# A change to a kernel

A Trainium2 kernel in Tile for eight cores. Each change is traced through the code before it is run; then its result is given, and at the end why.

## The inputs

From the reference program:

~~~python
kernel_name = 'mk_conv_preact_d2_conv_nhwc768_00b6f5'
~~~

The reference program's inputs, by name, type and shape, before any split over the cores:

~~~text
x: bfloat16 [4, 32, 32, 768]
L0_conv_Wq: bfloat16 [768, 768]
L0_conv_bq: bfloat16 [768]
L0_conv_Wk: bfloat16 [768, 768]
L0_conv_bk: bfloat16 [768]
L0_conv_Wv: bfloat16 [768, 768]
L0_conv_bv: bfloat16 [768]
L0_conv_Wp: bfloat16 [768, 768]
L0_conv_bp: bfloat16 [768]
L0_conv_rel_h: bfloat16 [63, 64]
L0_conv_rel_w: bfloat16 [63, 64]
L1_conv_w_qkv: bfloat16 [2304, 768]
L1_conv_b_qkv: bfloat16 [2304]
L1_conv_w_pool_q: bfloat16 [3, 3, 1, 64]
L1_conv_w_pool_k: bfloat16 [3, 3, 1, 64]
L1_conv_w_pool_v: bfloat16 [3, 3, 1, 64]
L1_conv_g_q: bfloat16 [64]
L1_conv_b_q: bfloat16 [64]
L1_conv_g_k: bfloat16 [64]
L1_conv_b_k: bfloat16 [64]
L1_conv_g_v: bfloat16 [64]
L1_conv_b_v: bfloat16 [64]
L1_conv_rel_pos_h: bfloat16 [127, 64]
L1_conv_rel_pos_w: bfloat16 [127, 64]
L1_conv_w_proj: bfloat16 [768, 768]
L1_conv_b_proj: bfloat16 [768]
~~~

## The kernel

This version passes the check below. Parts that the changes do not touch are left out, as marked.

~~~python
import numpy as np
import ml_dtypes
import concourse.tile as tile
from concourse import bass, mybir
from concourse.libnrt import (
    PhysicalAddress,
    TRN2_NUM_CORES_PER_NODE,
    get_dma_mask_from_physical,
    logical_to_physical_core_id,
)
from concourse.kernels.custom_comms.operand import DstId, remote_transfer
BF = mybir.dt.bfloat16
F32 = mybir.dt.float32
ACT = mybir.ActivationFunctionType
ALU = mybir.AluOpType
AX = mybir.AxisListType
POOL = mybir.EngineType.Pool
SP = mybir.EngineType.SP
NODE = TRN2_NUM_CORES_PER_NODE
C = 768
NCT = 6
TOK = 1024
NPAIR = 3
EPS = 1e-5
SAFE = (1e-20, 1e20)
CHUNKS = ([(0, 512), (512, 256), (768, 128), (896, 128)], [(0, 384), (384, 256), (640, 128), (768, 128), (896, 128)])
BANKS = {"s": 3, "o": 2, "cv": 3}
PIECES = [[3, 3], [3, 3], [3, 3], [4, 2]]
def input_shard_spec():
    b = ("core_a", "core_b")
    return {
        "x": (b, None, None, None),
        "L0_conv_Wq": (None, "hbm"),
        "L0_conv_Wk": (None, "hbm"),
        "L0_conv_Wv": (None, "hbm"),
        "L0_conv_bq": ("hbm",),
        "L0_conv_bk": ("hbm",),
        "L0_conv_bv": ("hbm",),
        "L0_conv_Wp": ("hbm", None),
        "L1_conv_w_proj": ("hbm", None),
        "L1_conv_b_proj": ("hbm",),
    }
def _constants():
    bf = ml_dtypes.bfloat16
    ident = np.eye(128, dtype=np.float32).astype(bf)
    anti = np.zeros((128, 64), np.float32)
    for j in range(63):
        anti[j, 62 - j] = 1.0
    t = np.arange(TOK)
    oh = np.zeros((64, TOK), np.float32)
    oh[t // 32, t] = 1.0
    oh[32 + t % 32, t] = 1.0
    g = np.arange(384) // 24
    gm = (g[:, None] == g[None, :]).astype(np.float32)
    gm = np.ascontiguousarray(gm.reshape(3, 128, 3, 128).transpose(1, 0, 2, 3))
    cen = np.tile(np.eye(64, dtype=np.float32) - 1.0 / 64.0, (2, 1))
    return ident, anti.astype(bf), oh.astype(bf), gm.astype(bf), cen.astype(np.float32)
def _peer(arm, rank):
    log = arm.logical
    pd = logical_to_physical_core_id(log - log % 8 + rank, 0, trn_type="TRN2")
    pa = PhysicalAddress.from_phys(pd)
    return DstId(rid=pa.rid, pnc=pa.pnc), get_dma_mask_from_physical(arm.pa.phys, pd)
def _arrivals(arm):
    phys = [logical_to_physical_core_id(arm.logical + r, 0, trn_type="TRN2") for r in range(8)]
    return sum(bin(get_dma_mask_from_physical(p, phys[0])).count("1") for p in phys)
def kernel(tc, ins, outs):
    nc = tc.nc
    out = outs[0]
    pid = nc.partition_id()
    unsafe = _pass(tc, ins, out, pid % 2, False)
    with tc.If(unsafe > 0):
        _pass(tc, ins, out, pid % 2, True)
def _pass(tc, ins, out, hf, true_max):
    nc = tc.nc
    mm = nc.tensor.matmul
    act = nc.scalar.activation
    vec = nc.vector
    tg = "t" if true_max else "f"
    ident_np, anti_np, oh_np, gm_np, cen_np = _constants()
    with (
        tc.sbuf_pool(name="const", bufs=1) as cp,
        tc.sbuf_pool(name="work", bufs=1) as wp,
        tc.sbuf_pool(name="rot", bufs=2) as rp,
        tc.psum_pool(name="ps", bufs=1) as psp,
    ):
        def bank(tag, shape, dt=F32, name=None):
            return psp.tile(shape, dt, name=name or tag, tag=tag, bufs=BANKS[tag])
        nc.scalar.preload_act_table_set("natural_log_exp_and_others")
        epst = cp.tile([128, 1], F32, name="epst")
        vec.memset(epst[:], EPS)
        xv = ins["x"][:].rearrange("b h w c -> (b h w) c").rearrange("(t p) c -> p t c", p=128)
        xtok = wp.tile([128, 8, C], BF, name="xtok", tag="xn")
        ident = cp.tile([128, 128], BF, name="ident")
        nc.sync.dma_start(out=ident[:], in_=nc.inline_tensor(ident_np, name=tg + "c_ident")[:])
        for i in range(4):
            nc.sync.dma_start(out=xtok[:, 2 * i:2 * i + 2, :], in_=xv[:, 2 * i:2 * i + 2, :])
        gm = cp.tile([128, 3, 3, 128], BF, name="gm")
        nc.sync.dma_start(out=gm[:], in_=nc.inline_tensor(gm_np, name=tg + "c_gm")[:])
        ones = cp.tile([128, 1], BF, name="ones")
        vec.memset(ones[:], 1.0)
        w0 = {}
        for k in ("q", "k", "v"):
            w0[k] = wp.tile([128, NCT, 384], BF, name="w0" + k, tag="w0" + k)
        def load0(k):
            nc.sync.dma_start(out=w0[k][:], in_=ins["L0_conv_W" + k][:].rearrange("(t p) n -> p t n", p=128))
        def small(name, eng, src, cols, pat, **kw):
            raw = cp.tile([128, cols], BF, name=name)
            eng.dma_start(out=raw[:], in_=src.rearrange(pat, **kw))
            return raw
        anti = cp.tile([128, 64], BF, name="anti")
        nc.sync.dma_start(out=anti[:], in_=nc.inline_tensor(anti_np, name=tg + "c_anti")[:])
        def rel_raw(name, eng, src):
            r = cp.tile([63, 2, 64], BF, name=name)
            for j in range(2):
                eng.dma_start(out=r[:, j, :], in_=src[0:63, :])
            return r
        rels = {"h0": rel_raw("relh0", nc.sync, ins["L0_conv_rel_h"][:]), "w0": rel_raw("relw0", nc.sync, ins["L0_conv_rel_w"][:])}
        load0("q")
        bq0 = small("bq0", nc.sync, ins["L0_conv_bq"][:], 3, "(t p) -> p t", p=128)
        bk0 = small("bk0", nc.sync, ins["L0_conv_bk"][:], 3, "(t p) -> p t", p=128)
        load0("k")
        QA = wp.tile([128, 6, TOK], BF, name="QA")
        KA = wp.tile([128, 6, TOK], BF, name="KA")
        oh = nc.inline_tensor(oh_np, name=tg + "c_oh")
        for h in range(2):
            sl = slice(64, 128) if h % 2 == 0 else slice(0, 64)
            nc.sync.dma_start(out=KA[sl, h::2, :], in_=oh[:].unsqueeze(1).to_broadcast([64, 3, TOK]))
        load0("v")
        bv0 = small("bv0", nc.sync, ins["L0_conv_bv"][:], 3, "(t p) -> p t", p=128)
        bp0 = small("bp0", nc.sync, ins["L0_conv_bp"][:], 6, "(t p) -> p t", p=128)
        wp0 = wp.tile([128, NPAIR, C], BF, name="wp0")
        nc.sync.dma_start(out=wp0[:], in_=ins["L0_conv_Wp"][:].rearrange("(t p) n -> p t n", p=128))
        wq1r = wp.tile([128, 3, 3, C], BF, name="wq1r", tag="A")
        for t in range(3):
            nc.sync.dma_start(
                out=wq1r[:, t],
                in_=ins["L1_conv_w_qkv"][bass.ds(hf * 384 + t * 768, 384), :].rearrange("(a p) c -> p a c", p=128),
            )
        wp1r = wp.tile([128, 3, 2, 384], BF, name="wp1r", tag="B")
        for j, off in enumerate((hf * 384, 384 - hf * 384)):
            nc.sync.dma_start(
                out=wp1r[:, :, j, :],
                in_=ins["L1_conv_w_proj"][:, bass.ds(off, 384)].rearrange("(a p) c -> p a c", p=128),
            )
        rels["h1"] = rel_raw("relh1", nc.gpsimd, ins["L1_conv_rel_pos_h"][:])
        rels["w1"] = rel_raw("relw1", nc.gpsimd, ins["L1_conv_rel_pos_w"][:])
        bp1 = small("bp1", nc.gpsimd, ins["L1_conv_b_proj"][:], 3, "(t p) -> p t", p=128)
        b1 = []
        for t, nm in enumerate("qkv"):
            raw = cp.tile([128, 6], BF, name="b1" + nm)
            for j in range(2):
                nc.gpsimd.dma_start(out=raw[64 * j:64 * j + 64, :],
                                  in_=ins["L1_conv_b_qkv"][bass.ds(hf * 384 + t * 768, 384)].rearrange("(a p) -> p a", p=64))
            b1.append(raw)
        def vec64(name):
            raw = cp.tile([128, 1], BF, name=name)
            for j in range(2):
                nc.gpsimd.dma_start(out=raw[64 * j:64 * j + 64, :], in_=ins[name][:].rearrange("(p o) -> p o", o=1))
            return raw
        gq, gk, gv = (vec64("L1_conv_g_" + k) for k in "qkv")
        lbq, lbk, lbv = (vec64("L1_conv_b_" + k) for k in "qkv")
        cen = cp.tile([128, 64], F32, name="cen")
        nc.gpsimd.dma_start(out=cen[:], in_=nc.inline_tensor(cen_np, name=tg + "c_cen")[:])
        D = cp.tile([128, 3, 3, 128], BF, name="D")
        DS = cp.tile([128, 3, 2, 2, 64], BF, name="DS")
        nc.gpsimd.memset(DS[:], 0.0)
        lo, hi = slice(0, 64), slice(64, 128)
        wcs = []
        for t, k in enumerate("qkv"):
            raw = cp.tile([128, 9], BF, name="wc" + k)
            for j in range(2):
                nc.gpsimd.dma_start(
                    out=raw[64 * j:64 * j + 64, :],
                    in_=ins["L1_conv_w_pool_" + k][:].rearrange("a b o c -> c (a b o)"),
                )
            wcs.append(raw)
        tabs = {}
        for k in ("h0", "w0", "h1", "w1"):
            tabs[k] = cp.tile([128, 160], BF, name="tab" + k)
            vec.memset(tabs[k][:], 0.0)
        V0 = wp.tile([128, 8, 6, 65], BF, name="V0")
        nc.gpsimd.memset(V0[:, :, :, 64:65], 1.0)
        gqf, gkf = (cp.tile([128, 1], F32, name=n) for n in ("gqf", "gkf"))
        def conv_weights():
            nc.gpsimd.tensor_copy(gqf[:], gq[:])
            nc.gpsimd.tensor_copy(gkf[:], gk[:])
            for t in range(3):
                f = wcs[t]
                for dy in range(3):
                    for src, dst, dx in ((lo, lo, 1), (hi, lo, 2), (lo, hi, 0), (hi, hi, 1)):
                        nc.gpsimd.tensor_scalar_mul(D[src, t, dy, dst], cen[src, :], f[src, 3 * dy + dx:3 * dy + dx + 1])
                    for cd, dx in ((0, 2), (1, 0)):
                        src = hi if dy == 1 else lo
                        nc.gpsimd.tensor_scalar_mul(DS[src, t, cd, dy // 2, :], cen[src, :], f[src, 3 * dy + dx:3 * dy + dx + 1])
        flip = [0]
        def evac_bias(o, i, b):
            flip[0] ^= 1
            if flip[0]:
                vec.tensor_scalar(o, i, b, None, ALU.add)
            else:
                act(o, i, ACT.Identity, bias=b, scale=1.0)
        def evac(o, i, on_act=None):
            flip[0] ^= 1
            if flip[0] if on_act is None else not on_act:
                vec.tensor_copy(o, i)
            else:
                act(o, i, ACT.Copy)
        def build_table(name, raw, base):
            tab = tabs[name]
            ps = bank("cv", [128, 64], F32, "tps")
            behind(mm(ps[:, 0:63], raw[:].rearrange("p a d -> p (a d)"), anti[0:63, 0:63], start=True, stop=True), anchor[0])
            act(tab[0:64, base + 64:base + 127], ps[0:64, 0:63], ACT.Copy, scale=8.0)
            act(tab[64:128, base:base + 63], ps[64:128, 0:63], ACT.Copy, scale=8.0)
            return tab
        def relative(QP, th, tw):
            RH = rp.tile([128, NPAIR, TOK], BF, name="RH", tag="P", bufs=3)
            RW = rp.tile([128, NPAIR, TOK], BF, name="RW", tag="P", bufs=3)
            QV = QP[:].rearrange("p h (a b) -> p h a b", b=32)
            for g0 in range(0, 32, 5):
                n = min(5, 32 - g0)
                ph = bank("s", [128, 5, NPAIR, 32], F32, "relh")
                for i in range(n):
# ... lines 223 to 226 left out
                for i in range(n):
                    s = 31 - (g0 + i)
                    mm(pw[:, i], tw[:, s:s + 128], QV[:, :, :, g0 + i], start=True, stop=True)
                evac(RW[:].rearrange("p h (a b) -> p b h a", b=32)[:, g0:g0 + n], pw[:, 0:n])
            nc.sync.dma_start(out=QA[64:96, 0::2, :], in_=RH[64:96])
            nc.sync.dma_start(out=QA[96:128, 0::2, :], in_=RW[96:128])
            nc.sync.dma_start(out=QA[0:32, 1::2, :], in_=RH[0:32])
            nc.sync.dma_start(out=QA[32:64, 1::2, :], in_=RW[32:64])
        def split_pair(eng, dst, src, p, sl):
            eng.tensor_copy(dst[0:64, 2 * p, sl], src[0:64])
            eng.tensor_copy(dst[64:128, 2 * p + 1, sl], src[64:128])
        def inv_sqrt(v):
            act(v, v, ACT.Ln, bias=epst[:], scale=1.0)
            return act(v, v, ACT.Exp, scale=-0.5)
        anchor = [None]
        def gn_coeffs(sums, n):
            sp = rp.tile([128, 2, 3, 2, 2], BF, name="gsp", tag="gsp")
            vec.tensor_copy(sp[:, 0], sums)
            vec.tensor_tensor(sp[:, 1], sums, sp[:, 0], ALU.subtract)
            ps = bank("cv", [128, 3, 2, 2], F32, "gps")
            for s in range(3):
                ts = [(t, k) for t in range(3) if abs(t - s) <= 1 for k in range(2)]
                for i, (t, k) in enumerate(ts):
                    m = mm(ps[:, s], gm[:, t, s, :], sp[:, k, t], start=i == 0, stop=i == len(ts) - 1)
            ps = ps[:].rearrange("p s a v -> p (s a) v")
            anchor[0] = m
            ng = rp.tile([128, NCT], F32, name="ng", tag="ng")
            vec.tensor_scalar(ng[:], ps[:, :, 0], -1.0 / n, None, ALU.mult)
            sq = rp.tile([128, NCT], F32, name="gsq", tag="gsq")
            vec.tensor_tensor(sq[:], ng[:], ng[:], ALU.mult)
            r = rp.tile([128, NCT], F32, name="gr", tag="gr")
            vec.scalar_tensor_tensor(r[:], ps[:, :, 1], 1.0 / n, sq[:], ALU.mult, ALU.subtract)
            vec.tensor_scalar(r[:], r[:], 0.0, None, ALU.max)
            inv_sqrt(r[:])
            return r, ng
        def normalise(dst, src, r, ng, sl):
            nmr = rp.tile([128, NCT], F32, name="gnmr", tag="gnmr")
            for ct in range(NCT):
                if ct == 1:
                    vec.tensor_tensor(nmr[:], ng[:], r[:], ALU.mult)
                k = ct % 3 * 2 + ct // 3
                if ct % 3 == 2:
                    act(dst[:, ct, sl], src[:, ct, sl], ACT.Identity, bias=nmr[:, k:k + 1], scale=r[:, k:k + 1])
                else:
                    vec.tensor_scalar(dst[:, ct, sl], src[:, ct, sl], ng[:, k:k + 1], r[:, k:k + 1], ALU.add, ALU.mult)
        turned = [None]
        rall = cp.tile([128, 2, 6, 8], F32, name="rall")
        def attention(L, V, fill, finish, keys):
            OT = wp.tile([128, NPAIR * TOK], BF, name=f"OT{L}", tag="OT")
            order = [(c, h) for c in range(len(CHUNKS[L])) for h in range(6)]
            P = {}
            O = {}
            def scores(i):
                c, h = order[i]
                t0, n = CHUNKS[L][c]
                P[i] = rp.tile([128, 8, n], BF, name="P", tag="P", bufs=3)
# ... lines 283 to 285 left out
                def block(k0):
                    s = bank("s", [128, per, n], F32, "S")
                    for j in range(per):
                        mm(s[:, j], keys(h, k0 + j), QA[:, h, t0:t0 + n], start=True, stop=True)
                    act(P[i][:, k0:k0 + per, :], s[:], ACT.Exp, scale=0.125)
                return [lambda k0=k0: block(k0) for k0 in range(0, 8, per)]
            def shifted_scores(p, h, t0, n):
                for q0 in range(0, n, 128):
# ... lines 294 to 296 left out
                    m = rp.tile([128, 2], F32, name="m", tag="m")
# ... lines 298 to 301 left out
                    e = rp.tile([128, 8, 128], BF, name="e", tag="kp")
# ... lines 303 to 308 left out
            def values(i):
# ... lines 310 to 312 left out
                if h % 2 == 0:
                    O[c, h // 2] = rp.tile([128, nq, 2, 64], BF, name="O", tag="O", bufs=2)
                o = O[c, h // 2]
                box = []
                def av(qt):
                    if not box:
                        box.append(bank("o", [128, nq, 65], F32, "po"))
                    for kt in range(8):
                        mm(box[0][:, qt], P[i][:, kt, qt * 128:(qt + 1) * 128], V[:, kt, h, :], start=kt == 0, stop=kt == 7)
                def norm():
                    po = box[0]
                    r = rall[:, L, h, t0 // 128:t0 // 128 + nq]
                    vec.reciprocal(r, po[:, :, 64])
                    vec.tensor_tensor(o[:, :, h % 2, :], po[:, :, 0:64], r.unsqueeze(2).to_broadcast([128, nq, 64]), ALU.mult)
                def last():
                    av(nq - 1)
                    norm()
                return [lambda qt=qt: av(qt) for qt in range(nq - 1)] + [last]
            def turn(i):
                c, h = order[i]
                t0, n = CHUNKS[L][c]
                o, p = O[c, h // 2], h // 2
                pt = bank("o" if L == 1 and c == 0 else "cv", [128, n], BF, "pt")
                for qt in range(n // 128):
                    nc.tensor.transpose(pt[:, qt * 128:(qt + 1) * 128], o[:, qt].rearrange("p a d -> p (a d)"), ident[:])
                dst = OT[:, NPAIR * t0 + p * n:NPAIR * t0 + (p + 1) * n]
                if L == 0:
                    turned[0] = vec.tensor_scalar(dst, pt[:], bv0[:, p:p + 1], None, ALU.add)
                else:
                    turned[0] = vec.scalar_tensor_tensor(dst, pt[:], gv[:], QR[:, p, t0:t0 + n], ALU.mult, ALU.add)
            queue = {}
            def merge(i, first, blocks):
                for f in first:
                    f()
# ... lines 347 to 356 left out
            def after(i):
                c, h = order[i]
                s = i + 1 if h == 5 else i + 2
                if h % 2 == 1:
                    queue.setdefault(s, []).append(lambda: turn(i))
                if h == 5:
                    for d, fs in finish(OT, c).items():
                        queue.setdefault(s + d, []).extend(fs)
# ... lines 365 to 394 left out
        def behind(later, earlier):
            tc.add_manual_dep(later.ins, earlier.ins.name,
                              mybir.DependencyInfo(mybir.DependencyClass.NoSync, mybir.DependencyReason.DATA), reason="order")
        def warm(src, n, cols, anchor=None):
            w = bank("cv", [128, 512], F32, "warm")
            for _ in range(n):
                m = mm(w[:, 0:cols], src[:, 0:128], src[:, 0:cols], start=True, stop=True)
                if anchor is not None:
                    behind(m, anchor)
                anchor = m
        xT = wp.tile([128, NCT, TOK], BF, name="xT")
        wsrc = cp.tile([128, 512], BF, name="wsrc")
        vec.memset(wsrc[:], 0.0)
        warm(wsrc, 5, 512)
        def turn_x(tt, anchor=None):
            pt = bank("s", [128, NCT, 128], BF, "xt")
            for ct in range(NCT):
                t = nc.tensor.transpose(pt[:, ct], xtok[:, tt, ct * 128:(ct + 1) * 128], ident[:])
                if anchor is not None:
                    behind(t, anchor)
            evac(xT[:, :, tt * 128:(tt + 1) * 128], pt[:], on_act=True)
        gsum = bank("cv", [128, 3, 2, 2, 8], F32, "gsum")
        for g in range(4):
            xs = rp.tile([128, 2, C], BF, name="xs", tag="P", bufs=3)
            for j in range(2):
                tt = 2 * g + j
                vec.tensor_tensor(xs[:, j], xtok[:, tt], xtok[:, tt], ALU.mult)
                if g < 3:
                    turn_x(tt)
                for k, src in enumerate((xtok[:, tt], xs[:, j])):
                    for ct in range(NCT):
                        m = mm(gsum[:, ct % 3, ct // 3, k, tt:tt + 1], src[:, ct * 128:(ct + 1) * 128], ones[:], start=True, stop=True)
        sums = rp.tile([128, 3, 2, 2], F32, name="sums", tag="sums")
        vec.tensor_reduce(sums[:], gsum[:], AX.X, ALU.add)
        for tt in (6, 7):
            turn_x(tt, m)
        g0 = gn_coeffs(sums[:], 24.0 * TOK)
        xn = wp.tile([128, NCT, TOK], BF, name="xn0", tag="xn")
        for c in range(2):
            normalise(xn, xT, *g0, slice(c * 512, (c + 1) * 512))
            if c == 0:
                th0 = build_table("h0", rels["h0"], 0)
                tw0 = build_table("w0", rels["w0"], 32)
                warm(wsrc, 3, 512, anchor[0])
        def project(tag, w, cols, x, c):
            ps = bank(tag, [128, 512], F32, "pj0")
            for ct in range(NCT):
                mm(ps[:], w[:, ct, cols], x[:, ct, c * 512:(c + 1) * 512], start=ct == 0, stop=ct == NCT - 1)
            return ps
        QP0 = wp.tile([128, NPAIR, TOK], BF, name="QP0", tag="QP")
        for c in range(2):
# ... lines 446 to 450 left out
        def key0(p, c):
            sl = slice(c * 512, (c + 1) * 512)
            ps = project("cv", w0["k"], slice(p * 128, (p + 1) * 128), xn, c)
            kp = rp.tile([128, 512], BF, name="kp", tag="kp")
            evac_bias(kp[:], ps[:], bk0[:, p:p + 1])
            split_pair(vec, KA, kp[:], p, sl)
        def val0(tt):
            ps = bank("cv", [128, 384], F32, "pv")
            for ct in range(NCT):
                mm(ps[:], xn[:, ct, tt * 128:(tt + 1) * 128], w0["v"][:, ct, :], start=ct == 0, stop=ct == NCT - 1)
            vec.tensor_copy(V0[:, tt, :, 0:64], ps[:].rearrange("p (h d) -> p h d", d=64))
        relative(QP0, th0, tw0)
# ... lines 463 to 466 left out
        def bias_x():
            for ct in range(NCT):
                vec.tensor_scalar(xT[:, ct], xT[:, ct], bp0[:, ct:ct + 1], None, ALU.add)
        wq1T = wp.tile([128, NCT, 1152], BF, name="wq1T")
        wp1T = wp.tile([128, NCT, 384], BF, name="wp1T")
        def tr_wq(t, ct2, on_act, anchor):
            pt = bank("cv", [128, 2, 384], BF, "wt")
            for j in range(2):
                for a in range(3):
                    m = nc.tensor.transpose(pt[:, j, a * 128:(a + 1) * 128], wq1r[:, t, a, (ct2 + j) * 128:(ct2 + j + 1) * 128], ident[:])
                    if anchor is not None:
                        behind(m, anchor)
            evac(wq1T[:, ct2:ct2 + 2, t * 384:(t + 1) * 384], pt[:], on_act=on_act)
        def tr_wp(ct2, on_act):
            pt = bank("cv", [128, 2, 384], BF, "wt2")
            for j in range(2):
                ct = ct2 + j
                for a in range(3):
                    nc.tensor.transpose(pt[:, j, a * 128:(a + 1) * 128],
                                        wp1r[:, a, ct // 3, (ct % 3) * 128:(ct % 3 + 1) * 128], ident[:])
            evac(wp1T[:, ct2:ct2 + 2, :], pt[:], on_act=on_act)
        def wq_steps(t, on_act=False, anchor=None):
            return [lambda ct2=ct2: tr_wq(t, ct2, on_act, anchor) for ct2 in range(0, NCT, 2)]
        tab1 = []
        def tables1():
            tab1.extend((build_table("h1", rels["h1"], 0), build_table("w1", rels["w1"], 32)))
        fill0 = {
            0: [lambda tt=tt: val0(tt) for tt in range(4, 8)],
            1: [lambda c=c: key0(1, c) for c in range(2)],
            2: [lambda c=c: key0(2, c) for c in range(2)],
            3: [conv_weights, bias_x],
            7: wq_steps(0),
            8: [lambda ct2=ct2: tr_wp(ct2, False) for ct2 in range(0, NCT, 2)],
            9: [tables1],
        }
        RCV = wp.tile([128, NCT * TOK], BF, name="RCV")
        RO = wp.tile([128, NPAIR * TOK], BF, name="RO")
        LAST = len(CHUNKS[1]) - 1
        G = [nc.dram_tensor(f"{tg}gather{j}", [8, 128, 384], BF)[:] for j in range(7)]
        GS = wp.tile([128, 8, 384], BF, name="GS")
        G.append(GS[:].rearrange("p r n -> r p n"))
        ok = wp.tile([128, 1], F32, name="ok")
        oks = wp.tile([128, 8, 1], F32, name="oks")
        acc = xT
        st1 = cp.tile([128, NCT, len(CHUNKS[0]), 6], F32, name="st1")
        with tc.collective(
            replica_groups=[list(range(8))],
            shared_outs=[RCV[:], RO[:], GS[:], oks[:]] + G[:7],
            sems=sum(len(p) for p in PIECES) + len(CHUNKS[1]) + 8 + 1,
        ) as cc:
            sem = iter(cc.sems)
            def send(s, mk):
                for arm in tc.SwitchCoreId([POOL], n=NODE):
                    to, src, dst = mk(arm.logical % 8)
                    did, mask = _peer(arm, to)
                    cc.remote_dma_fused([
                        remote_transfer(dst_ids=[did], dma_engine_mask=mask, remote_sem=s.sem, src=src, dst=dst)
                    ])
            lastpp = [None]
            def finish0(OT, c):
                t0, n = CHUNKS[0][c]
                sl = slice(t0, t0 + n)
                early, late = [], []
                ct0 = 0
                for k in PIECES[c]:
                    snd = rp.tile([128, k, n], BF, name="snd", tag="snd", bufs=2) if c < len(CHUNKS[0]) - 1 else wp.tile([128, k, n], BF, name=f"snd{ct0}")
                    dst = RCV[:, NCT * t0 + ct0 * n:NCT * t0 + (ct0 + k) * n]
                    s = next(sem)
                    a = acc[:, ct0:ct0 + k, sl]
                    def part(j, snd=snd, ct0=ct0):
                        ps = bank("cv", [128, n], F32, "pp")
                        for p in range(NPAIR):
                            o = NPAIR * t0 + p * n
                            lastpp[0] = mm(ps[:], wp0[:, p, (ct0 + j) * 128:(ct0 + j + 1) * 128], OT[:, o:o + n], start=p == 0, stop=p == NPAIR - 1)
                        evac(snd[:, j], ps[:], on_act=True if c == len(CHUNKS[0]) - 1 else None)
                    def go(snd=snd, dst=dst, s=s, a=a):
                        send(s, lambda r: (r ^ 1, snd[:].rearrange("p k n -> p (k n)"), dst))
                        (nc.gpsimd if c >= 2 else vec).tensor_tensor(a, a, snd[:], ALU.add)
                    def recv(k=k, dst=dst, s=s, a=a):
                        cc.wait_inc(s, 16, acquire=[dst])
                        vec.tensor_tensor(a, a, dst.rearrange("p (k n) -> p k n", k=k), ALU.add)
                    def stats(ct):
                        vec.bn_stats(st1[:, ct, c], acc[:, ct, sl])
                    early += [lambda j=j, f=part: f(j) for j in range(k)] + [go]
                    late += [recv] + [lambda ct=ct0 + j, f=stats: f(ct) for j in range(k)]
                    ct0 += k
                plan = {0: early}
                for i, f in enumerate(late):
                    plan.setdefault(3 + (i + 1) // 2, []).append(f)
                return plan
            attention(0, V0, fill0, finish0, lambda h, kt: KA[:, h, kt * 128:(kt + 1) * 128])
            mv = rp.tile([128, 3, 2, 2], F32, name="mv", tag="mv")
            for t in range(NCT):
                vec.bn_aggr(mv[:, t % 3, t // 3], st1[:, t])
            sq1 = rp.tile([128, 3, 2], F32, name="sq1", tag="sq1")
            vec.tensor_tensor(sq1[:], mv[:, :, :, 0], mv[:, :, :, 0], ALU.mult)
            vec.tensor_tensor(mv[:, :, :, 1], mv[:, :, :, 1], sq1[:], ALU.add)
            for f in wq_steps(1, True, lastpp[0]) + wq_steps(2, True, lastpp[0]):
                f()
            g1 = gn_coeffs(mv[:], 24.0)
            xn1 = wp.tile([128, NCT, TOK], BF, name="xn1", tag="xn")
            warm(wsrc, 4, 512, anchor[0])
            normalise(xn1, acc, *g1, slice(0, TOK))
            QP1 = wp.tile([128, NPAIR, TOK], BF, name="QP1", tag="QP")
            QR = wp.tile([128, NPAIR, TOK], BF, name="QR", tag="A")
            pads = []
            for tag in ("xa", "w0k", "w0v", "w0q"):
                x = wp.tile([128, 3, 34, 16], BF, name="pad" + tag, tag=tag)
                nc.gpsimd.memset(x[:], 0.0)
                pads.append([x[:, j] for j in range(3)])
            units = [(0, h) for h in range(6)]
            for p in range(NPAIR):
                units += [(1, 2 * p), (1, 2 * p + 1), (2, 2 * p), (2, 2 * p + 1)]
            cvs, yys = {}, {}
# ... lines 581 to 595 left out
            def unit_conv(u):
# ... lines 597 to 607 left out
                sq = rp.tile([128, 8, 64], BF, name="sq", tag="sq")
                y = pc[:].rearrange("p a (f d) -> p (a f) d", d=64)
                act(sq[:], y, ACT.Square, scale=0.125)
                rs = rp.tile([128, 8], F32, name="rs", tag="rs")
                vec.tensor_reduce(rs[:], sq[:], AX.X, ALU.add)
                cvs[u] = y, rs
            def unit_scale(u):
                t, h = units[u]
                y, rs = cvs.pop(u)
                scaled[0] = inv_sqrt(rs[:])
                rb = rs[:].unsqueeze(2).to_broadcast([128, 8, 64])
                if t == 2:
                    scaled[1] = vec.tensor_tensor(V0[:, :, h, 0:64], y, rb, ALU.mult)
                    return
                if h % 2 == 0:
                    yys[t, h // 2] = rp.tile([128, 8, 2, 64], BF, name="yy", tag="yy")
                scaled[1] = vec.tensor_tensor(yys[t, h // 2][:, :, h % 2, :], y, rb, ALU.mult)
# ... lines 625 to 634 left out
                def tok(ap):
                    return ap.rearrange("p (b m f) -> p b m f", b=4, f=2)
# ... lines 637 to 663 left out
            xr = wp.tile([128, 3, TOK], BF, name="xr", tag="B")
            def residual():
                for q in range(3):
                    qr = vec.tensor_scalar(QR[:, q], QP1[:, q], lbv[:], None, ALU.add)
                    r = vec.tensor_scalar(xr[:, q], acc[:, bass.ds(hf * 3 + q, 1), :].squeeze(1), bp1[:, q:q + 1], None, ALU.add)
                    behind(r, qr)
            fill1 = {i: pair_steps(10 + 2 * i, "cv") for i in range(5)}
            fill1[0].append(residual)
            ov = out[:].rearrange("b h w c -> b (h w) c")
            bad = cp.tile([1, 1], mybir.dt.int32, name="bad")
            def finish1(OT, c):
# ... lines 675 to 679 left out
                fin = rp.tile([128, nt, 384], BF, name="fin", tag="snd", bufs=2)
                def swap():
                    send(s1, lambda r: (r ^ 1, OT[:, blk], RO[:, blk]))
                def arrive():
                    cc.wait_inc(s1, 16, acquire=[RO[:, blk]])
                def part(j):
                    ps = bank("cv", [128, 384], F32, "fo")
# ... lines 687 to 703 left out
                def store(j):
                    ts = t0 + j * 128
                    for arm in tc.SwitchCoreId([POOL, SP], n=NODE):
                        if arm.logical % 8 == 0:
                            cc.wait_inc(s2[j], _arrivals(arm), acquire=[GS[:] if c == LAST else G[ts // 128]])
                            for b in range(4):
                                if c in (LAST - 1, LAST - 2):
                                    for h in range(2):
                                        nc.sync.dma_start(out=ov[b, ts:ts + 128, h * 384:(h + 1) * 384], in_=G[ts // 128][2 * b + h])
                                    continue
                                src = GS[:, 2 * b:2 * b + 2, :] if c == LAST else G[ts // 128][2 * b:2 * b + 2].rearrange("h p n -> p h n")
                                dst = ov[b, ts:ts + 128, :].rearrange("p (h n) -> p h n", h=2)
                                nc.sync.dma_start(out=dst, in_=src)
                def check():
                    rr = rall[:].rearrange("p a b c -> p (a b c)")
                    inr = [rp.tile([128, 96], F32, name=f"inr{j}") for j in range(2)]
                    behind(vec.tensor_scalar(inr[0][:], rr, SAFE[0], None, ALU.is_gt), turned[0])
                    behind(vec.tensor_scalar(inr[1][:], rr, SAFE[1], None, ALU.is_lt), turned[0])
                    vec.tensor_tensor(inr[0][:], inr[0][:], inr[1][:], ALU.mult)
                    vec.tensor_reduce(ok[:], inr[0][:], AX.X, ALU.min)
                    s = next(sem)
                    cc.remote_dma_broadcast_einops(oks[:], ok[:], remote_sem=s, repeat="R p f -> S p R f")
                    def judge():
                        cc.wait_inc(s, 16, acquire=[oks[:]])
                        okb = rp.tile([128, 2], BF, name="okb")
                        vec.memset(okb[:, 1:2], 1.0)
                        vec.tensor_reduce(okb[:, 0:1], oks[:], AX.XY, ALU.min)
                        cnt = bank("cv", [1, 1], F32, "cnt")
                        mm(cnt[:], okb[:, 0:1], okb[:, 1:2], start=True, stop=True)
                        vec.tensor_scalar(bad[:], cnt[:], 127.5, None, ALU.is_lt)
                    judges.append(judge)
# ... lines 735 to 748 left out
~~~

## The check

Each version is built for the chip and then run in the instruction-level simulator with its race detector on. The run must end, and the outputs must be finite and agree with the reference within bounds. A version can fail by a data race, a semaphore race, a deadlock, NaN or inf, wrong values, a read of memory that it has not written, or a refusal by the build. The simulator fills memory that was never written with NaN and refuses most reads of bytes that still belong to an earlier tile. Tile gives a tile its slot at its first write; tiles of one tag take their slots in the order in which the code first writes them, while other ready work may be reordered; a deadlock over slots is found when the kernel is built.

## Change 1, to the kernel above

~~~diff
--- before.py
+++ after.py
@@ -22,10 +22,11 @@
 TOK = 1024
 NPAIR = 3
 EPS = 1e-5
+NEAR = ((0, 1), (0, 1, 2), (1, 2))
 SAFE = (1e-20, 1e20)
 CHUNKS = ([(0, 512), (512, 256), (768, 128), (896, 128)], [(0, 384), (384, 256), (640, 128), (768, 128), (896, 128)])
 BANKS = {"s": 3, "o": 2, "cv": 3}
-PIECES = [[3, 3], [3, 3], [3, 3], [4, 2]]
+PIECES = [[3, 3], [3, 3], [3, 3], [6]]
 def input_shard_spec():
     b = ("core_a", "core_b")
     return {
@@ -36,7 +37,6 @@
         "L0_conv_bq": ("hbm",),
         "L0_conv_bk": ("hbm",),
         "L0_conv_bv": ("hbm",),
-        "L0_conv_Wp": ("hbm", None),
         "L1_conv_w_proj": ("hbm", None),
         "L1_conv_b_proj": ("hbm",),
     }
@@ -52,9 +52,10 @@
     oh[32 + t % 32, t] = 1.0
     g = np.arange(384) // 24
     gm = (g[:, None] == g[None, :]).astype(np.float32)
-    gm = np.ascontiguousarray(gm.reshape(3, 128, 3, 128).transpose(1, 0, 2, 3))
+    gm = gm.reshape(3, 128, 3, 128).transpose(0, 2, 1, 3)
+    gm = np.ascontiguousarray(np.stack([gm[t, s] for s in range(3) for t in NEAR[s]]).transpose(1, 0, 2))
     cen = np.tile(np.eye(64, dtype=np.float32) - 1.0 / 64.0, (2, 1))
-    return ident, anti.astype(bf), oh.astype(bf), gm.astype(bf), cen.astype(np.float32)
+    return ident, anti.astype(bf), oh.astype(bf), gm.astype(np.float32), cen.astype(np.float32)
 def _peer(arm, rank):
     log = arm.logical
     pd = logical_to_physical_core_id(log - log % 8 + rank, 0, trn_type="TRN2")
@@ -88,13 +89,15 @@
         nc.scalar.preload_act_table_set("natural_log_exp_and_others")
         epst = cp.tile([128, 1], F32, name="epst")
         vec.memset(epst[:], EPS)
+        mhalf = cp.tile([128, 8], F32, name="mhalf")
+        vec.memset(mhalf[:], -0.5)
         xv = ins["x"][:].rearrange("b h w c -> (b h w) c").rearrange("(t p) c -> p t c", p=128)
         xtok = wp.tile([128, 8, C], BF, name="xtok", tag="xn")
         ident = cp.tile([128, 128], BF, name="ident")
         nc.sync.dma_start(out=ident[:], in_=nc.inline_tensor(ident_np, name=tg + "c_ident")[:])
         for i in range(4):
             nc.sync.dma_start(out=xtok[:, 2 * i:2 * i + 2, :], in_=xv[:, 2 * i:2 * i + 2, :])
-        gm = cp.tile([128, 3, 3, 128], BF, name="gm")
+        gm = cp.tile([128, 7, 128], F32, name="gm")
         nc.sync.dma_start(out=gm[:], in_=nc.inline_tensor(gm_np, name=tg + "c_gm")[:])
         ones = cp.tile([128, 1], BF, name="ones")
         vec.memset(ones[:], 1.0)
@@ -128,8 +131,11 @@
         load0("v")
         bv0 = small("bv0", nc.sync, ins["L0_conv_bv"][:], 3, "(t p) -> p t", p=128)
         bp0 = small("bp0", nc.sync, ins["L0_conv_bp"][:], 6, "(t p) -> p t", p=128)
-        wp0 = wp.tile([128, NPAIR, C], BF, name="wp0")
-        nc.sync.dma_start(out=wp0[:], in_=ins["L0_conv_Wp"][:].rearrange("(t p) n -> p t n", p=128))
+        wp0 = wp.tile([128, 2 * NPAIR, C], BF, name="wp0")
+        def load_wp(j):
+            src = ins["L0_conv_Wp"][bass.ds(hf * 384, 384) if j == 0 else bass.ds(384 - hf * 384, 384), :]
+            nc.sync.dma_start(out=wp0[:, 3 * j:3 * j + 3, :], in_=src.rearrange("(t p) n -> p t n", p=128))
+        load_wp(0)
         wq1r = wp.tile([128, 3, 3, C], BF, name="wq1r", tag="A")
         for t in range(3):
             nc.sync.dma_start(
@@ -142,6 +148,7 @@
                 out=wp1r[:, :, j, :],
                 in_=ins["L1_conv_w_proj"][:, bass.ds(off, 384)].rearrange("(a p) c -> p a c", p=128),
             )
+        load_wp(1)
         rels["h1"] = rel_raw("relh1", nc.gpsimd, ins["L1_conv_rel_pos_h"][:])
         rels["w1"] = rel_raw("relw1", nc.gpsimd, ins["L1_conv_rel_pos_w"][:])
         bp1 = small("bp1", nc.gpsimd, ins["L1_conv_b_proj"][:], 3, "(t p) -> p t", p=128)
@@ -163,7 +170,7 @@
         nc.gpsimd.dma_start(out=cen[:], in_=nc.inline_tensor(cen_np, name=tg + "c_cen")[:])
         D = cp.tile([128, 3, 3, 128], BF, name="D")
         DS = cp.tile([128, 3, 2, 2, 64], BF, name="DS")
-        nc.gpsimd.memset(DS[:], 0.0)
+        vec.memset(DS[:], 0.0)
         lo, hi = slice(0, 64), slice(64, 128)
         wcs = []
         for t, k in enumerate("qkv"):
@@ -202,9 +209,8 @@
         def evac(o, i, on_act=None):
             flip[0] ^= 1
             if flip[0] if on_act is None else not on_act:
-                vec.tensor_copy(o, i)
-            else:
-                act(o, i, ACT.Copy)
+                return vec.tensor_copy(o, i)
+            return act(o, i, ACT.Copy)
         def build_table(name, raw, base):
             tab = tabs[name]
             ps = bank("cv", [128, 64], F32, "tps")
@@ -239,25 +245,21 @@
             act(v, v, ACT.Ln, bias=epst[:], scale=1.0)
             return act(v, v, ACT.Exp, scale=-0.5)
         anchor = [None]
-        def gn_coeffs(sums, n):
-            sp = rp.tile([128, 2, 3, 2, 2], BF, name="gsp", tag="gsp")
-            vec.tensor_copy(sp[:, 0], sums)
-            vec.tensor_tensor(sp[:, 1], sums, sp[:, 0], ALU.subtract)
-            ps = bank("cv", [128, 3, 2, 2], F32, "gps")
+        def over_groups(ps, parts, first=0):
             for s in range(3):
-                ts = [(t, k) for t in range(3) if abs(t - s) <= 1 for k in range(2)]
-                for i, (t, k) in enumerate(ts):
-                    m = mm(ps[:, s], gm[:, t, s, :], sp[:, k, t], start=i == 0, stop=i == len(ts) - 1)
-            ps = ps[:].rearrange("p s a v -> p (s a) v")
-            anchor[0] = m
-            ng = rp.tile([128, NCT], F32, name="ng", tag="ng")
-            vec.tensor_scalar(ng[:], ps[:, :, 0], -1.0 / n, None, ALU.mult)
-            sq = rp.tile([128, NCT], F32, name="gsq", tag="gsq")
+                for i, v in enumerate(parts):
+                    for j, t in enumerate(NEAR[s]):
+                        k = sum(len(x) for x in NEAR[:s]) + j
+                        m = mm(ps[:, s], gm[:, k, :], v[:, t], start=i == 0 and j == 0, stop=i == len(parts) - 1 and j == len(NEAR[s]) - 1)
+            return m
+        def gn_coeffs(sx, cm, second):
+            sq, e, r, ng = (rp.tile([128, NCT], F32, name=n, tag=n) for n in ("gsq", "ge", "gr", "ng"))
+            vec.tensor_scalar(ng[:], sx, -cm, None, ALU.mult)
+            second(e[:])
             vec.tensor_tensor(sq[:], ng[:], ng[:], ALU.mult)
-            r = rp.tile([128, NCT], F32, name="gr", tag="gr")
-            vec.scalar_tensor_tensor(r[:], ps[:, :, 1], 1.0 / n, sq[:], ALU.mult, ALU.subtract)
-            vec.tensor_scalar(r[:], r[:], 0.0, None, ALU.max)
-            inv_sqrt(r[:])
+            vec.tensor_tensor(r[:], e[:], sq[:], ALU.subtract)
+            vec.tensor_scalar(r[:], r[:], EPS, None, ALU.max)
+            nc.gpsimd.tensor_tensor(r[:], r[:], mhalf[:, 0:NCT], ALU.pow)
             return r, ng
         def normalise(dst, src, r, ng, sl):
             nmr = rp.tile([128, NCT], F32, name="gnmr", tag="gnmr")
@@ -403,8 +405,7 @@
                     behind(m, anchor)
                 anchor = m
         xT = wp.tile([128, NCT, TOK], BF, name="xT")
-        wsrc = cp.tile([128, 512], BF, name="wsrc")
-        vec.memset(wsrc[:], 0.0)
+        wsrc = DS[:].rearrange("p t c k d -> p (t c k d)")
         warm(wsrc, 5, 512)
         def turn_x(tt, anchor=None):
             pt = bank("s", [128, NCT, 128], BF, "xt")
@@ -428,7 +429,11 @@
         vec.tensor_reduce(sums[:], gsum[:], AX.X, ALU.add)
         for tt in (6, 7):
             turn_x(tt, m)
-        g0 = gn_coeffs(sums[:], 24.0 * TOK)
+        gps0 = bank("cv", [128, 3, 2, 2], F32, "gps")
+        anchor[0] = over_groups(gps0, [sums[:]])
+        gv0 = gps0[:].rearrange("p s a v -> p (s a) v")
+        N = 24.0 * TOK
+        g0 = gn_coeffs(gv0[:, :, 0], 1.0 / N, lambda e: vec.tensor_scalar(e, gv0[:, :, 1], 1.0 / N, EPS, ALU.mult, ALU.add))
         xn = wp.tile([128, NCT, TOK], BF, name="xn0", tag="xn")
         for c in range(2):
             normalise(xn, xT, *g0, slice(c * 512, (c + 1) * 512))
@@ -469,14 +474,14 @@
                 vec.tensor_scalar(xT[:, ct], xT[:, ct], bp0[:, ct:ct + 1], None, ALU.add)
         wq1T = wp.tile([128, NCT, 1152], BF, name="wq1T")
         wp1T = wp.tile([128, NCT, 384], BF, name="wp1T")
-        def tr_wq(t, ct2, on_act, anchor):
-            pt = bank("cv", [128, 2, 384], BF, "wt")
+        def tr_wq(t, ct2, on_act, anchor, tag="cv"):
+            pt = bank(tag, [128, 2, 384], BF, "wt")
             for j in range(2):
                 for a in range(3):
                     m = nc.tensor.transpose(pt[:, j, a * 128:(a + 1) * 128], wq1r[:, t, a, (ct2 + j) * 128:(ct2 + j + 1) * 128], ident[:])
                     if anchor is not None:
                         behind(m, anchor)
-            evac(wq1T[:, ct2:ct2 + 2, t * 384:(t + 1) * 384], pt[:], on_act=on_act)
+            return evac(wq1T[:, ct2:ct2 + 2, t * 384:(t + 1) * 384], pt[:], on_act=on_act)
         def tr_wp(ct2, on_act):
             pt = bank("cv", [128, 2, 384], BF, "wt2")
             for j in range(2):
@@ -499,7 +504,7 @@
             8: [lambda ct2=ct2: tr_wp(ct2, False) for ct2 in range(0, NCT, 2)],
             9: [tables1],
         }
-        RCV = wp.tile([128, NCT * TOK], BF, name="RCV")
+        RCV = wp.tile([128, NCT * TOK - NPAIR * CHUNKS[0][-1][1]], BF, name="RCV")
         RO = wp.tile([128, NPAIR * TOK], BF, name="RO")
         LAST = len(CHUNKS[1]) - 1
         G = [nc.dram_tensor(f"{tg}gather{j}", [8, 128, 384], BF)[:] for j in range(7)]
@@ -508,7 +513,7 @@
         ok = wp.tile([128, 1], F32, name="ok")
         oks = wp.tile([128, 8, 1], F32, name="oks")
         acc = xT
-        st1 = cp.tile([128, NCT, len(CHUNKS[0]), 6], F32, name="st1")
+        st1 = cp.tile([128, NCT, len(CHUNKS[0]) - 1, 6], F32, name="st1")
         with tc.collective(
             replica_groups=[list(range(8))],
             shared_outs=[RCV[:], RO[:], GS[:], oks[:]] + G[:7],
@@ -522,14 +527,61 @@
                     cc.remote_dma_fused([
                         remote_transfer(dst_ids=[did], dma_engine_mask=mask, remote_sem=s.sem, src=src, dst=dst)
                     ])
-            lastpp = [None]
+            LAST0 = len(CHUNKS[0]) - 1
+            fresh = rp.tile([128, 3, 2, 6], F32, name="fresh", tag="fresh")
+            prior = rp.tile([128, 3, 2, 6], F32, name="prior", tag="prior")
+            vec.memset(prior[:], 0.0)
+            def prior_sums():
+                mv = rp.tile([128, 3, 2, 2], F32, name="mv", tag="mv")
+                for t in range(NCT):
+                    vec.bn_aggr(mv[:, t % 3, t // 3], st1[:, t])
+                m = CHUNKS[0][LAST0][0]
+                sq1 = rp.tile([128, 3, 2], F32, name="sq1", tag="sq1")
+                vec.tensor_tensor(sq1[:], mv[:, :, :, 0], mv[:, :, :, 0], ALU.mult)
+                vec.tensor_tensor(sq1[:], mv[:, :, :, 1], sq1[:], ALU.add)
+                vec.tensor_scalar(prior[:, :, :, 0], sq1[:], float(m), None, ALU.mult)
+                vec.tensor_scalar(prior[:, :, :, 1], mv[:, :, :, 0], m / 64.0, None, ALU.mult)
+            def finish_last(OT, c):
+                t0, n = CHUNKS[0][c]
+                sl = slice(t0, t0 + n)
+                mine, dst = OT[:, NPAIR * t0:NPAIR * (t0 + n)], RCV[:, NCT * t0:NCT * t0 + NPAIR * n]
+                s = next(sem)
+                pps = {}
+                def own(ct):
+                    pps[ct] = bank("s" if ct < 3 else "cv", [128, n], F32, "pp")
+                    w = slice(ct * 128, (ct + 1) * 128)
+                    mm(pps[ct][:], ident[:], acc[:, ct, sl], start=True, stop=False)
+                    for p in range(NPAIR):
+                        m = mm(pps[ct][:], wp0[:, p, w], mine[:, p * n:(p + 1) * n], start=False, stop=False)
+                    return m
+                def go():
+                    send(s, lambda r: (r ^ 1, mine, dst))
+                def all_own():
+                    for ct in range(NCT):
+                        m = own(ct)
+                    todo = [(t, ct2) for t in (1, 2) for ct2 in range(0, NCT, 2)]
+                    for i, (t, ct2) in enumerate(todo):
+                        e = tr_wq(t, ct2, i % 2 == 1, m, "o")
+                        if i % 2 == 0:
+                            behind(e, turned[0])
+                def arrive():
+                    cc.wait_inc(s, 16, acquire=[dst])
+                    for ct in range(NCT):
+                        w = slice(ct * 128, (ct + 1) * 128)
+                        for p in range(NPAIR):
+                            mm(pps[ct][:], wp0[:, NPAIR + p, w], dst[:, p * n:(p + 1) * n], start=False, stop=p == NPAIR - 1)
+                        vec.bn_stats(fresh[:, ct % 3, ct // 3], pps[ct][:])
+                        act(acc[:, ct, sl], pps[ct][:], ACT.Copy)
+                return {0: [go, all_own], 8: [prior_sums, arrive]}
             def finish0(OT, c):
                 t0, n = CHUNKS[0][c]
+                if c == LAST0:
+                    return finish_last(OT, c)
                 sl = slice(t0, t0 + n)
                 early, late = [], []
                 ct0 = 0
                 for k in PIECES[c]:
-                    snd = rp.tile([128, k, n], BF, name="snd", tag="snd", bufs=2) if c < len(CHUNKS[0]) - 1 else wp.tile([128, k, n], BF, name=f"snd{ct0}")
+                    snd = rp.tile([128, k, n], BF, name="snd", tag="snd", bufs=2)
                     dst = RCV[:, NCT * t0 + ct0 * n:NCT * t0 + (ct0 + k) * n]
                     s = next(sem)
                     a = acc[:, ct0:ct0 + k, sl]
@@ -537,8 +589,8 @@
                         ps = bank("cv", [128, n], F32, "pp")
                         for p in range(NPAIR):
                             o = NPAIR * t0 + p * n
-                            lastpp[0] = mm(ps[:], wp0[:, p, (ct0 + j) * 128:(ct0 + j + 1) * 128], OT[:, o:o + n], start=p == 0, stop=p == NPAIR - 1)
-                        evac(snd[:, j], ps[:], on_act=True if c == len(CHUNKS[0]) - 1 else None)
+                            mm(ps[:], wp0[:, p, (ct0 + j) * 128:(ct0 + j + 1) * 128], OT[:, o:o + n], start=p == 0, stop=p == NPAIR - 1)
+                        evac(snd[:, j], ps[:])
                     def go(snd=snd, dst=dst, s=s, a=a):
                         send(s, lambda r: (r ^ 1, snd[:].rearrange("p k n -> p (k n)"), dst))
                         (nc.gpsimd if c >= 2 else vec).tensor_tensor(a, a, snd[:], ALU.add)
@@ -555,15 +607,16 @@
                     plan.setdefault(3 + (i + 1) // 2, []).append(f)
                 return plan
             attention(0, V0, fill0, finish0, lambda h, kt: KA[:, h, kt * 128:(kt + 1) * 128])
-            mv = rp.tile([128, 3, 2, 2], F32, name="mv", tag="mv")
-            for t in range(NCT):
-                vec.bn_aggr(mv[:, t % 3, t // 3], st1[:, t])
-            sq1 = rp.tile([128, 3, 2], F32, name="sq1", tag="sq1")
-            vec.tensor_tensor(sq1[:], mv[:, :, :, 0], mv[:, :, :, 0], ALU.mult)
-            vec.tensor_tensor(mv[:, :, :, 1], mv[:, :, :, 1], sq1[:], ALU.add)
-            for f in wq_steps(1, True, lastpp[0]) + wq_steps(2, True, lastpp[0]):
-                f()
-            g1 = gn_coeffs(mv[:], 24.0)
+            halves = fresh[:].rearrange("p t a (e v) -> p (t a) e v", e=2)
+            vec.scalar_tensor_tensor(halves[:, :, :, 0], halves[:, :, :, 1], 64.0, halves[:, :, :, 1], ALU.mult, ALU.mult)
+            gps1 = bank("o", [128, 3, 2, 6], F32, "gps")
+            anchor[0] = over_groups(gps1, [prior[:], fresh[:]])
+            R = rp.tile([128, NCT, 3], F32, name="R", tag="R")
+            vec.tensor_reduce(R[:], gps1[:].rearrange("p s a (e v) -> p (s a) v e", e=2), AX.X, ALU.add)
+            def second(e):
+                vec.scalar_tensor_tensor(e, R[:, :, 0], N * EPS, R[:, :, 2], ALU.add, ALU.add)
+                vec.tensor_scalar(e, e, 1.0 / N, None, ALU.mult)
+            g1 = gn_coeffs(R[:, :, 1], 64.0 / N, second)
             xn1 = wp.tile([128, NCT, TOK], BF, name="xn1", tag="xn")
             warm(wsrc, 4, 512, anchor[0])
             normalise(xn1, acc, *g1, slice(0, TOK))
@@ -716,7 +769,7 @@
                                 nc.sync.dma_start(out=dst, in_=src)
                 def check():
                     rr = rall[:].rearrange("p a b c -> p (a b c)")
-                    inr = [rp.tile([128, 96], F32, name=f"inr{j}") for j in range(2)]
+                    inr = [rp.tile([128, 96], F32, name=f"inr{j}", bufs=1) for j in range(2)]
                     behind(vec.tensor_scalar(inr[0][:], rr, SAFE[0], None, ALU.is_gt), turned[0])
                     behind(vec.tensor_scalar(inr[1][:], rr, SAFE[1], None, ALU.is_lt), turned[0])
                     vec.tensor_tensor(inr[0][:], inr[0][:], inr[1][:], ALU.mult)
~~~

### Trace

1. Hunks in order.
- `NEAR` is added. `PIECES[3]` goes from `[4, 2]` to `[6]`, which changes the semaphore count. The `L0_conv_Wp` shard entry goes.
- `gm` becomes seven fp32 blocks, tile `[128, 7, 128]` F32; `mhalf` `[128, 8]` is new.
- `wp0` doubles to six row blocks, loaded by `load_wp(0)` and `load_wp(1)`.
- The `DS` memset moves to VectorE, and `wsrc` becomes a view of `DS`.
- `evac` returns its instruction.
- `gn_coeffs` is split: `over_groups` does the matmuls, and a GpSimd `ALU.pow` replaces Ln/Exp.
- The layer-0 statistics use `gps0` (cv). `tr_wq` takes a tag.
- `RCV` shrinks by 384 columns and `st1` by one chunk.
- `fresh`, `prior`, `prior_sums` and `finish_last` are new: they send OT, hold six PSUM tiles on s/cv, and transpose `wq` in "o".
- `snd` always rotates; `lastpp` goes.
- The layer-1 statistics use `gps1` (o) and `R`. `inr` gets `bufs=1`.

2. Semaphores. `sum(len(p) for p in PIECES)` is now 2+2+2+1 = 7. `finish0` takes `next(sem)` twice for each of chunks 0, 1 and 2, and `finish_last` takes one: 7. The other terms are unchanged. The wait is `cc.wait_inc(s, 16, acquire=[dst])` on a semaphore used by this one transfer alone, so no other increment can meet it. Counts agree.

3. Weight rows. Does each core read the right half of the unsharded `L0_conv_Wp`? It has 768 rows. For `hf=0`, block 0 is rows 0–383 and block 1 rows 384–767; for `hf=1` the starts are 384 and 0. Own heads use `wp0[:, p, w]`; the peer's use `wp0[:, NPAIR + p, w]`. The destination is `r ^ 1`, whose `hf` is the opposite. Each OT already had its own `bv0` added in `turn`. Chunks 0–2 read only `wp0[:, p]` with p<3, the own half. Both halves are written by DMA under the name `wp0` before any matmul reads them, so the dependency is visible.

4. `RCV` bounds. Size is 6·1024 − 3·128 = 5760. Chunk 2 ends at 6·896 = 5376. The last `dst` is `[5376, 5376+384)`, ending at 5760. `mine` is OT columns 2688–3071, also 384. Shapes match.

5. Group matrices. The old `gm[p, t, s, m]` becomes block `gm[t, s]` stacked for `t in NEAR[s]`, then transposed to p first. The index `k` is 0,1 for s=0, 2,3,4 for s=1, 5,6 for s=2, which is the stacking order. Operands are both F32 (`gm` with `sums`, `prior` or `fresh`). Output `ps[:, s]` is 4 or 12 fp32 columns.
Could the three `start=True` matmuls in one bank damage one another? The Trainium skill, "PSUM — Partial Sum Buffer", states that `first_mm` clears bits, not data, over the bank. The s loop is outermost, so s=0 is complete before s=1 starts. No open sum is lost.

6. Layer-0 coefficients. `ng` = −sum/N. `e` = sumsq/N + EPS. `r` = max(e − ng², EPS), then power −0.5: the same 1/sqrt(var+EPS). Each VectorE instruction has at most one PSUM input. `mhalf[:, 0:NCT]` and `r` are in SBUF, so GpSimd touches no PSUM. `mhalf` is memset at the top. Is `ALU.pow` accepted for a GpSimd tensor_tensor? The Trainium skill does not say; no printed line contradicts it. `epst` and `inv_sqrt` stay for `unit_scale`.

7. `wsrc`. `DS` is 3·2·2·64 = 768 columns; `warm` reads 0:128 and 0:512. The VectorE memset precedes the first `warm`, so no NaN is read. `conv_weights` on GpSimd then writes parts of `DS`; the unwritten parts must stay zero, and the memset covers everything. The layer-1 `warm` reads finite filter values into a PSUM tile whose result nothing uses. Tile sees the write-after-read on `DS`.

8. Queue timing. Layer 0 has 24 items. Chunk 2 ends at i=17, so s=18; its late list has 8 entries, at 18+3 through 18+7, i.e. 21 to 25. Chunk 3 ends at i=23, s=24: `turn(23)` is queued at 24 before `go, all_own`; `prior_sums, arrive` are at 32. Turns 19 and 21 sit at 21 and 23. Thus `mine` is complete before `go`, and `st1` chunks 0–2 are written before `prior_sums`. How keys above 24 are drained is among lines 365–394, left out; the verdict does not rest on it. The old keys already reached 31.

9. Do six held PSUM tiles starve something? `own` takes three "s" and three "cv", exactly `BANKS`, and holds them until `arrive`. Between: `turn(23)` takes its cv tile earlier and frees it at its VectorE copy. Chunk-2 tail entries at 24 and 25 are `recv` and `bn_stats`, with no PSUM. `fill0` ends at key 9. `tr_wq(..., "o")` uses two banks in turn: tile 0 evacuated by VectorE, 1 by ScalarE, 2 reusing slot 0, up to 5. `values(23)` frees its "o" tile at `norm`, before `turn(23)`. After `arrive`, bn_stats and Copy free s/cv; `gps1` takes "o" and `warm` takes "cv". The edges `behind(m, ...)` on TensorE and `behind(e, turned[0])` on VectorE for even i point backwards in code order. Does `arrive` need anything the peer sends only after its own `arrive`? The peer's `go` needs only its OT. No cycle appears.

10. Accumulation in `own`. For each ct: identity × `acc` with start, three own products, later three peer products with stop on p=2. Each tile has its own bank, so the intervening transposes clear other banks only. `acc[:, ct, sl]` for columns 896–1023 holds xT plus `bp0` (from `bias_x` at key 3), not yet a projection; chunk 2's adds stop at column 895. The sum is the residual plus both projections, counted once. `bn_stats` and the ScalarE Copy both read one bank; Tile serialises them, and the Copy's write of `acc` follows the identity matmul's read.

11. Statistics algebra. `prior`: slot 0 = 896·(var+mean²), slot 1 = 896·mean/64, rest zero from the memset. `fresh` is two halves of three with 64 elements each; slot 0 of each half is overwritten with 64·mean², slot 1 is mean, slot 2 is taken as count·variance. Does that fit? Then 64·mean² plus slot 2 is the sum of squares. After reduction over e, R0+R2 is the sum of squares and 64·R1 the sum. `second` gives (R0 + N·EPS + R2)/N, with N=24576; `ng` uses −64/N. Group sums over 24 channels × 1024 tokens match N. Index `ct % 3, ct // 3` matches `k = ct % 3 * 2 + ct // 3`. The slot meaning of `bn_stats` is not stated by the Trainium skill, but the formula is consistent with it being count, mean, count·variance, and with `bn_aggr` weighting unequal chunks.

12. OT source reuse. OT1 shares tag "OT" with OT0, which the remote send now reads. Could OT1 overwrite it in flight? The send names `mine`, a slice of the tile, as its source, just as rotating `snd` tiles and the layer-1 `swap` do; the slot release depends on all accessors. It closes through Tile's tracking.

13. Space. `wp0` +4608, `gm` +1280, `fresh`/`prior` about +600; removed: last `snd` −1536, `wsrc` −1024, `RCV` −768, `inr` −768, `st1` −144. Net is about +2 KiB; the total cannot be formed from printed lines. `inr` is used once in `check`, so one slot is enough.

14. Weighing. No certain fault was found. The riskiest new access is the peer OT read by TensorE in `arrive`, closed by `cc.wait_inc(s, 16, acquire=[dst])`. What is left open is a refusal: the GpSimd `pow` and the SBUF fit. The forecast is that the version will pass.

Verdict before the run: it passes the check (chance of passing: 75 in 100).

### Result

The version passed the check.

## Why change 1 passed

A near version read memory that it had not written, or went out of bounds:

~~~text
concourse.bass_interp.WorkerFailure: Worker process crashed during simulation: 5 (exit code 1), 6 (exit code 1)
Worker 5 raised RuntimeError: Attempt to read data for sbuf tensor st1_676 (id: 78) accessed memory that's partially uninitialized
(The other workers' errors are in this exception's `raised`, and on stderr.)
~~~

From that version to this one:

~~~diff
--- before.py
+++ after.py
@@ -573,5 +573,5 @@
                         vec.bn_stats(fresh[:, ct % 3, ct // 3], pps[ct][:])
                         act(acc[:, ct, sl], pps[ct][:], ACT.Copy)
-                return {0: [go, prior_sums, all_own, arrive]}
+                return {0: [go, all_own], 8: [prior_sums, arrive]}
             def finish0(OT, c):
                 t0, n = CHUNKS[0][c]
~~~

The place where this could most easily break is `prior_sums`, whose `bn_aggr` reads all three chunk columns of `st1` for every channel tile. Tile orders a read after the writes that precede it in the code, so each `stats` call must be emitted first.

For chunk 2, `s` is 18 and `late` holds recv, three stats, recv, three stats. `3 + (i + 1) // 2` puts them at keys 21, 22, 22, 23, 23, 24, 24 and 25. The last, `stats` of channel tile 5, therefore sits at 25.

Chunk 3 has `s` 24. The passing plan `{0: [go, all_own], 8: [prior_sums, arrive]}` puts `prior_sums` at 32, after 25. The near version's `{0: [go, prior_sums, all_own, arrive]}` puts it at 24, before `stats` of tile 5 writes its third column. Its message reports a read of `st1_676` that is "partially uninitialized", which matches. The message names only the tensor, but the `bn_aggr` in `prior_sums` is the only printed read of `st1`, and by these keys tile 5 is the only channel tile still short of a column at that point.

The rule that decides is the order in which the code emits the accesses, together with the check's refusal of unwritten bytes. How the queue drains keys above 24 is in lines left out.

The trace in hindsight. The forecast was right. Step 8 decided it: the chunk-2 entries at "21 to 25" and `prior_sums` at 32 recount correctly, though step 14 named another access as the riskiest.

False: step 9, "Chunk-2 tail entries at 24 and 25 are `recv` and `bn_stats`". The two recv entries fall at 21 and 23, so 24 and 25 hold only `bn_stats`.

Step 8 also says of the draining of keys above 24 that "the verdict does not rest on it"; it does, since the last `stats` at 25 and `prior_sums` at 32 both need those keys drained in order, by lines left out. Step 11 rests on an inferred layout of `bn_stats`. The pass settles, for the build and the simulator, the drain, the GpSimd `pow`, the SBUF fit and the absence of a slot deadlock; it supports that layout within the check's bounds. None of this was run on a chip.

To carry over. When a change adds a reader of statistics to a keyed work queue, compute the key of the last writer's entry and compare it with the reader's key, since Tile makes a read wait only for writes emitted before it.
